# A change to a kernel

A Trainium2 kernel in Tile for eight cores. Each change is traced through the code before it is run; then its result is given, and at the end why.

## The reference

~~~python
import numpy as np
import jax
import jax.numpy as jnp
def _softmax(x, axis=-1):
    return jax.nn.softmax(x, axis=axis)
def _gelu(x):
    return jax.nn.gelu(x, approximate=True)
def _silu(x):
    return jax.nn.silu(x)
def _sigmoid(x):
    return jax.nn.sigmoid(x)
def _layernorm(x, axis=-1, eps=1e-05):
    m = jnp.mean(x, axis=axis, keepdims=True)
    v = jnp.var(x, axis=axis, keepdims=True)
    return (x - m) / jnp.sqrt(v + eps)
def _scatter_add(tgt, idx, src, axis=0):
    return tgt.at[idx].add(src)
def _segment_sum(src, seg, n):
    return jax.ops.segment_sum(src, seg, n)
kernel_name = 'mk_adaln_ffn_d1_seqx_r4_00b0e8'
def setup_float32(seed: int=0):
    np.random.seed(seed)
    _w = jnp.asarray
    def _rec_inputs():
        import jax
        import jax.numpy as jnp
        _rk = jax.random.key(0)
        x = -0.000125 + 0.9999 * jax.random.normal(jax.random.fold_in(_rk, 1), (32, 64, 1024), jnp.float32)
        _lenS = 64 - jax.random.randint(jax.random.fold_in(_rk, 7), (32,), 0, max(1, 64 // 4) + 1, jnp.int32)
        _lenS2 = 64 - jax.random.randint(jax.random.fold_in(_rk, 8), (32,), 0, max(1, 64 // 4) + 1, jnp.int32)
        cond_128 = 0.0061147 + 1.02565 * jax.random.normal(jax.random.fold_in(_rk, 11), (32, 128), jnp.float32)
        fside_S_0 = -0.022604 + 0.987366 * jax.random.normal(jax.random.fold_in(_rk, 12), (64,), jnp.float32)
        return (x, cond_128, fside_S_0)
    x, cond_128, fside_S_0 = _rec_inputs()
    def _L0_cond_setup():
        import jax, jax.numpy as jnp
        import numpy as np
        from jax import lax
        N, C_IN, L = (32, 64, 1024)
        C_OUT, K, GROUPS = (64, 9, 4)
        C_DIM, PAD, STRIDE = (128, 4, 1)
        key = jax.random.key(0)
        k1, k2, k3, k4, k5 = jax.random.split(key, 5)
        x = jax.random.normal(k1, (N, C_IN, L), dtype=jnp.float32)
        c = jax.random.normal(k2, (N, C_DIM), dtype=jnp.float32)
        weight = jax.random.normal(k3, (C_OUT, C_IN // GROUPS, K), dtype=jnp.float32)
        c_weight = jax.random.normal(k4, (C_OUT, C_DIM), dtype=jnp.float32)
        bias = jax.random.normal(k5, (C_OUT,), dtype=jnp.float32)
        return {'x': x, 'c': c, 'weight': weight, 'c_weight': c_weight, 'bias': bias}
    _L0_cond_all = _L0_cond_setup()
    _L0_cond_in = {k: v for k, v in _L0_cond_all.items() if k in ('weight', 'c_weight')}
    del _L0_cond_all
    def _L0_ffn_setup():
        import jax, jax.numpy as jnp
        import numpy as np
        SCALE = 16.0 / 8.0
        key = jax.random.key(0)
        ks = jax.random.split(key, 6)
        B, S, IN, OUT, E, R = (4, 512, 1024, 1024, 4, 8)
        x = jax.random.normal(ks[0], (B, S, IN), dtype=jnp.float32)
        W = jax.random.normal(ks[1], (OUT, IN), dtype=jnp.float32) * 0.02
        b = jax.random.normal(ks[2], (OUT,), dtype=jnp.float32) * 0.02
        A = jax.random.normal(ks[3], (E, R, IN), dtype=jnp.float32) * 0.02
        Bm = jax.random.normal(ks[4], (E, OUT, R), dtype=jnp.float32) * 0.02
        Wr = jax.random.normal(ks[5], (E, IN), dtype=jnp.float32) * 0.02
        return {'x': x, 'W': W, 'b': b, 'A': A, 'Bm': Bm, 'Wr': Wr}
    _L0_ffn_all = _L0_ffn_setup()
    _L0_ffn_in = {k: v for k, v in _L0_ffn_all.items() if k in ('W', 'b', 'A', 'Bm', 'Wr')}
    del _L0_ffn_all
    return {'x': x, 'cond_128': cond_128, 'fside_S_0': fside_S_0, 'L0_cond_weight': _L0_cond_in['weight'], 'L0_cond_c_weight': _L0_cond_in['c_weight'], 'L0_ffn_W': _L0_ffn_in['W'], 'L0_ffn_b': _L0_ffn_in['b'], 'L0_ffn_A': _L0_ffn_in['A'], 'L0_ffn_Bm': _L0_ffn_in['Bm'], 'L0_ffn_Wr': _L0_ffn_in['Wr']}
def reference_float32(x, cond_128, fside_S_0, L0_cond_weight, L0_cond_c_weight, L0_ffn_W, L0_ffn_b, L0_ffn_A, L0_ffn_Bm, L0_ffn_Wr):
    import jax
    import jax.numpy as jnp
    def _L0_cond_ref(x, c, weight, c_weight, bias):
        import jax, jax.numpy as jnp
        import numpy as np
        from jax import lax
        N, C_IN, L = (32, 64, 1024)
        C_OUT, K, GROUPS = (64, 9, 4)
        C_DIM, PAD, STRIDE = (128, 4, 1)
        out = lax.conv_general_dilated(x, weight, window_strides=(STRIDE,), padding=[(PAD, PAD)], dimension_numbers=('NCH', 'OIH', 'NCH'), feature_group_count=GROUPS)
        ctx = jnp.einsum('nd,od->no', c, c_weight)
        out = out + ctx[:, :, None] + bias[None, :, None]
        return out
    def _L0_ffn_ref(x, W, b, A, Bm, Wr):
        import jax, jax.numpy as jnp
        import numpy as np
        SCALE = 16.0 / 8.0
        base_out = jnp.einsum('bsi,oi->bso', x, W) + b
        gates = jax.nn.softmax(jnp.einsum('bsi,ei->bse', x, Wr), axis=-1)
        proj_r = jnp.einsum('bsi,eri->bser', x, A)
        lora_out = jnp.einsum('bser,eor->bseo', proj_r, Bm)
        lora_mix = jnp.einsum('bse,bseo->bso', gates * SCALE, lora_out)
        return base_out + lora_mix
    x = x + _L0_ffn_ref(_L0_cond_ref(x, cond_128, L0_cond_weight, L0_cond_c_weight, fside_S_0), L0_ffn_W, L0_ffn_b, L0_ffn_A, L0_ffn_Bm, L0_ffn_Wr)
    return x
_drawn_inputs = setup_float32
def setup_float32(seed=0):
    import zlib
    import numpy as np
    out = dict(_drawn_inputs(seed))
    spreads = {}
    factors = {'L0_ffn_b': 30.598}
    for name, (base, spread) in spreads.items():
        noise = np.random.default_rng([zlib.crc32(name.encode()), seed]).standard_normal(out[name].shape)
        drawn = base * np.exp(spread * noise) if base else spread * noise
        out[name] = jnp.asarray(drawn.astype(out[name].dtype))
    for name, factor in factors.items():
        out[name] = (out[name] * factor).astype(out[name].dtype)
    return out
def setup_inputs():
    return {k: jnp.asarray(v).astype(jnp.bfloat16) for k, v in setup_float32(0).items()}
def reference(**inputs):
    out = reference_float32(**{k: v.astype(jnp.float32) for k, v in inputs.items()})
    return jax.tree.map(lambda v: v.astype(jnp.bfloat16), out)
~~~

## The kernel

This version passes the check below.

~~~python
import numpy as np
import ml_dtypes
import concourse.bass as bass
from concourse import mybir
from concourse.libnrt import (
    PhysicalAddress,
    get_dma_mask_from_physical,
    logical_to_physical_core_id,
)
BF = mybir.dt.bfloat16
F32 = mybir.dt.float32
ACTF = mybir.ActivationFunctionType
ALU = mybir.AluOpType
AX = mybir.AxisListType
POOL = mybir.EngineType.Pool
SP = mybir.EngineType.SP
L = 1024
LB = 1032
GROUPS = [list(range(8))]
NARM = 256
CW = 256
def input_shard_spec():
    pair = ("core_a", "core_b")
    every = ("core_a", "core_b", "hbm")
    return {
        "x": (pair, None, None),
        "cond_128": (every, None),
        "L0_ffn_W": ("hbm", None),
        "L0_ffn_b": ("hbm",),
        "L0_ffn_Bm": (None, "hbm", None),
    }
def route(arm, rank):
    dst = logical_to_physical_core_id(
        arm.logical - arm.logical % 8 + rank, arm.node_id_4, trn_type="TRN2")
    pa = PhysicalAddress.from_phys(dst)
    return dict(pid=pa.pnc, routing_id=pa.rid,
                dma_engine_mask=get_dma_mask_from_physical(arm.pa.phys, dst))
def kernel(tc, ins, outs):
    with tc.manual_schedule():
        build(tc, ins, outs)
def build(tc, ins, outs):
    nc = tc.nc
    x, cond, side = ins["x"], ins["cond_128"], ins["fside_S_0"]
    cw, ccw = ins["L0_cond_weight"], ins["L0_cond_c_weight"]
    W, b, A, Bm, Wr = (ins["L0_ffn_" + k] for k in ("W", "b", "A", "Bm", "Wr"))
    out = outs[0]
    consts = np.zeros((128, 160), dtype=np.float32)
    consts[:, :128] = np.eye(128)
    for p in range(128):
        g = p // 16 % 2
        consts[p, 128 + 16 * g:144 + 16 * g] = 1.0
    ctab = nc.inline_tensor(consts.astype(ml_dtypes.bfloat16), name="ctab")
    with tc.tile_pool(name="sb", bufs=1) as sb, \
            tc.tile_pool(name="ps", bufs=1, space=bass.MemoryType.PSUM) as ps:
        cst = sb.tile([128, 160], BF, name="cst")
        wn = sb.tile([64, 144], BF, name="wn")
        xs = [sb.tile([128, 2, LB], BF, name=f"xs{t}") for t in range(2)]
        xr = [sb.tile([128, 2, 512], BF, name=f"xr{s}") for s in range(2)]
        sm = sb.tile([64, 128], BF, name="sm")
        cnd = sb.tile([4, 128], BF, name="cnd")
        srow = sb.tile([128, 64], BF, name="srow")
        ones = sb.tile([128, 128], BF, name="ones")
        ga_n = sb.tile([36, L], BF, name="ga_n")
        b_n = sb.tile([128, 4, 4, 8], BF, name="b_n")
        bt = sb.tile([128, 512], BF, name="bt")
        wnat = [sb.tile([128, L], BF, name=f"wnat{i}") for i in range(4)]
        wz = sb.tile([128, 256], BF, name="wz")
        wdup = sb.tile([64, 11, 2, 16], BF, name="wdup")
        mk32 = sb.tile([128, 2], F32, name="mk32")
        prp = [sb.tile([128, 128], BF, name=f"prp{i}") for i in range(4)]
        yT = [sb.tile([128, 8, 2, 2, 32], BF, name=f"yT{t}") for t in range(2)]
        yS = [sb.tile([128, 8, 128], BF, name=f"yS{t}") for t in range(2)]
        recv = [sb.tile([128, 8, CW], BF, name=f"rv{k}") for k in range(8)]
        nc.scalar.dma_start(out=wn[:], in_=cw.rearrange("o c k -> o (c k)"))
        nc.scalar.preload_act_table(ACTF.Exp)
        nc.gpsimd.dma_start(out=cst[:], in_=ctab[:, :])
        nc.gpsimd.dma_start(out=sm[:], in_=ccw[:, :])
        nc.gpsimd.dma_start(out=cnd[:], in_=cond[:, :])
        for t in range(2):
            flat = xs[t][:].rearrange("p n l -> p (n l)")
            for lo, hi in ((0, 4), (1027, LB + 4), (LB + 1027, 2 * LB)):
                nc.vector.memset(flat[:, lo:hi], 0.0)
        nc.vector.memset(wz[:], 0.0)
        nc.vector.memset(srow[:], 0.0)
        nc.vector.memset(ones[:], 1.0)
        nc.vector.memset(wdup[:, 0], 0.0)
        nc.vector.memset(wdup[:, 10], 0.0)
        nc.vector.memset(bt[:], 0.0)
        for i in range(4):
            nc.vector.memset(prp[i][:, 32:128], 0.0)
            nc.vector.memset(prp[i][:, 32:33], 1.0)
        for arm in tc.SwitchCoreId([SP], n=NARM):
            h = arm.logical % 2
            def load_x(t, n, gp):
                src = x[4 * h + 2 * t + n, gp * 32:gp * 32 + 32, :]
                nc.sync.dma_start(
                    out=xs[t][gp * 64:gp * 64 + 64, n, 4:1027],
                    in_=bass.AP(tensor=src.tensor, offset=src.offset,
                                ap=[[1, 2], [L, 32], [1, L - 1]]))
            def load_w(i):
                nc.sync.dma_start(out=wnat[i][:], in_=W[i * 128:(i + 1) * 128, :])
            def load_r(s):
                g = h ^ s
                nc.sync.dma_start(
                    out=xr[s][:],
                    in_=x[4 * g:4 * g + 4, :, h * 512:(h + 1) * 512]
                    .rearrange("(t n) c l -> (n c) t l", t=2))
            load_x(0, 0, 0)
            load_x(0, 0, 1)
            load_x(0, 1, 0)
            load_x(0, 1, 1)
            load_w(0)
            load_w(1)
            for n in range(2):
                for gp in range(2):
                    load_x(1, n, gp)
            load_r(0)
            load_r(1)
            load_w(2)
            load_w(3)
        nc.gpsimd.dma_start(out=srow[0:1, :], in_=side.rearrange("(a c) -> a c", a=1))
        nc.gpsimd.dma_start(out=b_n[:], in_=Bm.rearrange("e (p j) r -> p e j r", j=4))
        nc.gpsimd.dma_start(out=ga_n[0:32, :], in_=A.rearrange("e r i -> (e r) i"))
        nc.gpsimd.dma_start(out=ga_n[32:36, :], in_=Wr[:, :])
        with tc.collective(
            replica_groups=GROUPS, sems=10,
            shared_outs=[t_[:] for t_ in (*yS, *recv)],
        ) as cc:
            nc.gpsimd.dma_start(out=bt[32:33, :], in_=b.rearrange("(a c) -> a c", a=1))
            ident = cst[:, 0:128]
            misc = ps.tile([128, 512], F32, name="misc")
            def warm(n):
                for i in range(n):
                    nc.tensor.matmul(misc[:, 256:512], wz[:, 0:128], wz[:], start=True, stop=True)
            warm(9)
            wv = wn[:].rearrange("o (c k) -> o k c", k=9)
            nc.vector.tensor_copy(wdup[:, 1:10, 0, :], wv)
            nc.scalar.copy(wdup[:, 1:10, 1, :], wv)
            nc.vector.tensor_copy(mk32[:], cst[:, 128:160:16])
            pw = [ps.tile([128, 5, 32], F32, name=f"pw{i}", tag="bank", bufs=7) for i in range(2)]
            for d in range(10):
                for gp in range(2):
                    nc.tensor.matmul(
                        pw[d % 2][gp * 64:gp * 64 + 64, d // 2, :],
                        wdup[:, d:d + 2].rearrange("o s g c -> o (s g c)"),
                        cst[0:64, gp * 32:gp * 32 + 32], start=True, stop=True)
            t2 = sb.tile([128, 6, 4, 32], BF, name="t2")
            for r in range(4):
                m0 = r // 2
                src = pw[1 - r % 2]
                dst = t2[:, m0:m0 + 5, r, :]
                if r % 2 == 0:
                    nc.vector.tensor_tensor(
                        out=dst, in0=src[:],
                        in1=cst[:, 128:160].unsqueeze(1).to_broadcast([128, 5, 32]), op=ALU.mult)
                else:
                    for g in range(2):
                        nc.scalar.activation(
                            dst[:, :, 16 * g:16 * g + 16], src[:, :, 16 * g:16 * g + 16],
                            ACTF.Copy, scale=mk32[:, g:g + 1])
            smT = sb.tile([128, 68], BF, name="smT")
            beta = sb.tile([128, 4, 2, 32], F32, name="beta")
            def context():
                pm = ps.tile([128, 68], BF, name="pm", tag="bank", bufs=7)
                nc.tensor.transpose(pm[:, 64:68], cnd[:], cst[0:4, 0:4])
                nc.tensor.transpose(pm[:, 0:64], sm[:], cst[0:64, 0:64])
                nc.vector.tensor_copy(smT[:], pm[:])
            def bias():
                pb = ps.tile([128, 4, 64], F32, name="pb", tag="bank", bufs=7)
                nc.tensor.matmul(
                    pb[:], ones[:], srow[:].unsqueeze(1).to_broadcast([128, 4, 64]),
                    start=True, stop=False, skip_group_check=True)
                for n in range(4):
                    nc.tensor.matmul(
                        pb[:, n, :], smT[:, 64 + n:65 + n].to_broadcast([128, 128]), smT[:, 0:64],
                        start=False, stop=True, skip_group_check=True)
                nc.vector.tensor_copy(beta[:].rearrange("p n g c -> p n (g c)"), pb[:])
            prT = [sb.tile([128, 128], BF, name=f"prT{i}") for i in range(4)]
            gaT = sb.tile([128, 8, 36], BF, name="gaT")
            WT = sb.tile([128, 8, 4, 128], BF, name="WT")
            def conv_half(t, hh):
                pc = [ps.tile([128, 4, 2, 32], F32, name=f"pc{gp}", tag="bank", bufs=7)
                      for gp in range(2)]
                for n in range(2):
                    for m in (1, 2, 3, 4, 0, 5):
                        for gp in range(2):
                            r0, r1 = (0, 2) if m == 0 else (2, 4) if m == 5 else (0, 4)
                            o = 512 * hh + 2 * m
                            nc.tensor.matmul(
                                pc[gp][:, r0:r1, n, :],
                                xs[t][gp * 64:gp * 64 + 64, n, o:o + 509:4],
                                t2[gp * 64:gp * 64 + 64, m, r0:r1, :],
                                start=(m == 1), stop=(m == 5), skip_group_check=True)
                return pc
            def conv_evac(t, hh, pc):
                for gp in range(2):
                    nc.vector.tensor_tensor(
                        out=yT[t][:, 4 * hh:4 * hh + 4, :, gp, :], in0=pc[gp][:],
                        in1=beta[:, 2 * t:2 * t + 2, gp, :].unsqueeze(1)
                        .to_broadcast([128, 4, 2, 32]),
                        op=ALU.add)
            def pos(kt):
                o = 512 * (kt // 4) + kt % 4
                return slice(o, o + 509, 4)
            def wtrans(ot, engines):
                for i in range(2):
                    pt = ps.tile([128, 4, 128], BF, name="ptw", tag="bank", bufs=7)
                    for kt in range(4):
                        nc.tensor.transpose(pt[:, kt, :], wnat[ot][:, pos(4 * i + kt)], ident)
                    if engines[i] is nc.scalar:
                        nc.scalar.copy(WT[:, 4 * i:4 * i + 4, ot, :], pt[:])
                    else:
                        nc.vector.tensor_copy(WT[:, 4 * i:4 * i + 4, ot, :], pt[:])
            def router_weights():
                pg = ps.tile([128, 8, 36], BF, name="pga", tag="bank", bufs=7)
                for kt in range(8):
                    nc.tensor.transpose(pg[:, kt, :], ga_n[:, pos(kt)], cst[0:36, 0:36])
                nc.scalar.copy(gaT[:], pg[:])
            b_p = sb.tile([128, 4, 4, 8], BF, name="b_p")
            def lora_weights():
                pbt = ps.tile([128, 128], BF, name="pbt", tag="bank", bufs=7)
                nc.tensor.transpose(pbt[:], b_p[:].rearrange("p j e r -> p (j e r)"), ident)
                btv = bt[0:32, :].rearrange("k (p j) -> k j p", j=4)
                for j in range(4):
                    nc.scalar.activation(btv[:, j], pbt[32 * j:32 * j + 32, :], ACTF.Copy, scale=2.0)
            def ycol(tl, kt):
                t = tl // 2
                return yS[t][:, kt, :] if tl % 2 else yT[t][:, kt].rearrange("p n g c -> p (n g c)")
            def gates(tl):
                pg = misc[:, 40 * tl:40 * tl + 36]
                for kt in range(8):
                    nc.tensor.matmul(pg, ycol(tl, kt), gaT[:, kt, :], start=(kt == 0), stop=(kt == 7))
                nmx = sb.tile([128, 1], F32, name=f"nmx{tl}")
                nc.vector.tensor_reduce(out=nmx[:], in_=pg[:, 32:36], axis=AX.X, op=ALU.max, negate=True)
                ex = sb.tile([128, 4], F32, name=f"ex{tl}")
                sme = sb.tile([128, 1], F32, name=f"sme{tl}")
                nc.scalar.activation(ex[:], pg[:, 32:36], ACTF.Exp, bias=nmx[:], accum_out=sme[:])
                rs = sb.tile([128, 1], F32, name=f"rs{tl}")
                nc.vector.reciprocal(rs[:], sme[:])
                nc.vector.scalar_tensor_tensor(
                    out=prp[tl][:, 0:32].rearrange("p (e r) -> p e r", e=4),
                    in0=pg[:, 0:32].rearrange("p (e r) -> p e r", e=4), scalar=rs[:],
                    in1=ex[:].unsqueeze(2).to_broadcast([128, 4, 8]), op0=ALU.mult, op1=ALU.mult)
            def ptrans(tl):
                ppt = ps.tile([128, 128], BF, name="ppt", tag="bank", bufs=7)
                nc.tensor.transpose(ppt[:], prp[tl][:], ident)
                nc.vector.tensor_copy(prT[tl][:], ppt[:])
            pos_ = {}
            def base(k, mid=None):
                tl, c = k % 4, k // 4
                po = pos_[k] = ps.tile([128, CW], F32, name="po", tag="bank", bufs=7)
                for kt in range(8):
                    if kt == 6 and mid is not None:
                        ptrans(mid)
                    nc.tensor.matmul(
                        po[:], ycol(tl, kt),
                        WT[:, kt, c * 2:(c + 1) * 2, :].rearrange("p a c -> p (a c)"),
                        start=(kt == 0), stop=False)
            def fin(k):
                tl, c = k % 4, k // 4
                po = pos_.pop(k)
                nc.tensor.matmul(
                    po[:], prT[tl][:], bt[:, c * CW:(c + 1) * CW], start=False, stop=True)
                nc.vector.tensor_tensor(
                    out=recv[k][:, 0, :], in0=po[:],
                    in1=xr[tl % 2][:, tl // 2, c * CW:(c + 1) * CW], op=ALU.add)
            ov = out.rearrange("(p g t n) c l -> (n c) p g t l", g=2, t=2, n=2)
            def exchange(t, ks):
                for arm in tc.SwitchCoreId([POOL, SP] if ks else [POOL], n=NARM):
                    rank = arm.logical % 8
                    if rank == 0:
                        cc.wait_entry_barrier(synchronizes=[])
                    for k in ks:
                        tl, c = k % 4, k // 4
                        sem = cc.sems[2 + k]
                        if rank == 0:
                            cc.wait_inc(sem, 80, acquire=[recv[k][:]])
                            for h in range(2):
                                o = h * 512 + c * CW
                                nc.sync.dma_start(
                                    out=ov[:, :, h ^ (tl % 2), tl // 2, o:o + CW],
                                    in_=recv[k][:, h:8:2, :])
                        else:
                            cc.remote_dma(
                                recv[k][:, rank, :], recv[k][:, 0, :], remote_sem=sem,
                                **route(arm, 0))
                    if t is not None:
                        cc.remote_dma(
                            yS[t][:], yT[t][:].rearrange("p k n g c -> p k (n g c)"),
                            remote_sem=cc.sems[t], **route(arm, rank ^ 1))
                if t is not None:
                    cc.wait_inc(cc.sems[t], 16, acquire=[yS[t][:]])
            warm(1)
            context()
            warm(2)
            bias()
            warm(1)
            conv_evac(0, 0, conv_half(0, 0))
            conv_evac(0, 1, conv_half(0, 1))
            exchange(0, [])
            router_weights()
            wtrans(0, [nc.scalar, nc.vector])
            gates(0)
            nc.vector.tensor_copy(b_p[:], b_n[:].rearrange("p e j r -> p j e r"))
            wtrans(1, [nc.scalar, nc.vector])
            lora_weights()
            base(0, 0)
            fin(0)
            conv_evac(1, 0, conv_half(1, 0))
            gates(1)
            conv_evac(1, 1, conv_half(1, 1))
            exchange(1, [0])
            base(1, 1)
            fin(1)
            gates(2)
            wtrans(2, [nc.scalar, nc.scalar])
            base(2, 2)
            fin(2)
            wtrans(3, [nc.scalar, nc.scalar])
            gates(3)
            base(4)
            fin(4)
            base(3, 3)
            fin(3)
            for k in (5, 6, 7):
                base(k)
                fin(k)
            exchange(None, [1, 2, 4, 3, 5, 6, 7])
~~~

## The check

Each version is built for the chip and then run in the instruction-level simulator with its race detector on. The run must end, and the outputs must be finite and agree with the reference within bounds. A version can fail by a data race, a semaphore race, a deadlock, NaN or inf, wrong values, a read of memory that it has not written, or a refusal by the build. The simulator fills memory that was never written with NaN and refuses most reads of bytes that still belong to an earlier tile. Tile gives a tile its slot at its first write; tiles of one tag take their slots in the order in which the code first writes them, while other ready work may be reordered; a deadlock over slots is found when the kernel is built. The race detector takes semaphore waits and drains, with what follows from them, as order. Queue order serves between TensorE's matmuls and transposes, except in the row-tile case below; on another engine it does not order a compute instruction's write after an earlier compute instruction's read, whatever the distance. It also counts as data races, when nothing orders them, two engines on one PSUM bank and 32-partition quadrant, reads included; two matmuls from different row tiles of one tiling mode into one bank and quadrant; and two Pool instructions in which different Q7 cores both read or both write the same 16 partitions, the cores being counted from each operand's start partition. A wait on an engine's compute instruction covers its earlier compute instructions. Most reads of SBUF or PSUM bytes last written under another tensor's name are refused, padding included.

## Change 1, to the kernel above

~~~diff
--- before.py
+++ after.py
@@ -56,8 +56,7 @@
         wn = sb.tile([64, 144], BF, name="wn")
         xs = [sb.tile([128, 2, LB], BF, name=f"xs{t}") for t in range(2)]
         xr = [sb.tile([128, 2, 512], BF, name=f"xr{s}") for s in range(2)]
-        sm = sb.tile([64, 128], BF, name="sm")
-        cnd = sb.tile([4, 128], BF, name="cnd")
+        sm = sb.tile([128, 128], BF, name="sm")
         srow = sb.tile([128, 64], BF, name="srow")
         ones = sb.tile([128, 128], BF, name="ones")
         ga_n = sb.tile([36, L], BF, name="ga_n")
@@ -74,14 +73,15 @@
         nc.scalar.dma_start(out=wn[:], in_=cw.rearrange("o c k -> o (c k)"))
         nc.scalar.preload_act_table(ACTF.Exp)
         nc.gpsimd.dma_start(out=cst[:], in_=ctab[:, :])
-        nc.gpsimd.dma_start(out=sm[:], in_=ccw[:, :])
-        nc.gpsimd.dma_start(out=cnd[:], in_=cond[:, :])
         for t in range(2):
             flat = xs[t][:].rearrange("p n l -> p (n l)")
             for lo, hi in ((0, 4), (1027, LB + 4), (LB + 1027, 2 * LB)):
                 nc.vector.memset(flat[:, lo:hi], 0.0)
         nc.vector.memset(wz[:], 0.0)
+        nc.vector.memset(sm[:], 0.0)
         nc.vector.memset(srow[:], 0.0)
+        nc.gpsimd.dma_start(out=sm[0:64, :], in_=ccw[:, :])
+        nc.gpsimd.dma_start(out=sm[64:68, :], in_=cond[:, :])
         nc.vector.memset(ones[:], 1.0)
         nc.vector.memset(wdup[:, 0], 0.0)
         nc.vector.memset(wdup[:, 10], 0.0)
@@ -89,6 +89,14 @@
         for i in range(4):
             nc.vector.memset(prp[i][:, 32:128], 0.0)
             nc.vector.memset(prp[i][:, 32:33], 1.0)
+        def load_w(eng, i):
+            eng.dma_start(out=wnat[i][:], in_=W[i * 128:(i + 1) * 128, :])
+        def load_r(eng, h, s):
+            g = h ^ s
+            eng.dma_start(
+                out=xr[s][:],
+                in_=x[4 * g:4 * g + 4, :, h * 512:(h + 1) * 512]
+                .rearrange("(t n) c l -> (n c) t l", t=2))
         for arm in tc.SwitchCoreId([SP], n=NARM):
             h = arm.logical % 2
             def load_x(t, n, gp):
@@ -97,27 +105,16 @@
                     out=xs[t][gp * 64:gp * 64 + 64, n, 4:1027],
                     in_=bass.AP(tensor=src.tensor, offset=src.offset,
                                 ap=[[1, 2], [L, 32], [1, L - 1]]))
-            def load_w(i):
-                nc.sync.dma_start(out=wnat[i][:], in_=W[i * 128:(i + 1) * 128, :])
-            def load_r(s):
-                g = h ^ s
-                nc.sync.dma_start(
-                    out=xr[s][:],
-                    in_=x[4 * g:4 * g + 4, :, h * 512:(h + 1) * 512]
-                    .rearrange("(t n) c l -> (n c) t l", t=2))
             load_x(0, 0, 0)
             load_x(0, 0, 1)
             load_x(0, 1, 0)
             load_x(0, 1, 1)
-            load_w(0)
-            load_w(1)
+            load_w(nc.sync, 0)
+            load_w(nc.sync, 1)
             for n in range(2):
                 for gp in range(2):
                     load_x(1, n, gp)
-            load_r(0)
-            load_r(1)
-            load_w(2)
-            load_w(3)
+            load_r(nc.sync, h, 0)
         nc.gpsimd.dma_start(out=srow[0:1, :], in_=side.rearrange("(a c) -> a c", a=1))
         nc.gpsimd.dma_start(out=b_n[:], in_=Bm.rearrange("e (p j) r -> p e j r", j=4))
         nc.gpsimd.dma_start(out=ga_n[0:32, :], in_=A.rearrange("e r i -> (e r) i"))
@@ -132,7 +129,7 @@
             def warm(n):
                 for i in range(n):
                     nc.tensor.matmul(misc[:, 256:512], wz[:, 0:128], wz[:], start=True, stop=True)
-            warm(9)
+            warm(10)
             wv = wn[:].rearrange("o (c k) -> o k c", k=9)
             nc.vector.tensor_copy(wdup[:, 1:10, 0, :], wv)
             nc.scalar.copy(wdup[:, 1:10, 1, :], wv)
@@ -145,7 +142,7 @@
                         wdup[:, d:d + 2].rearrange("o s g c -> o (s g c)"),
                         cst[0:64, gp * 32:gp * 32 + 32], start=True, stop=True)
             t2 = sb.tile([128, 6, 4, 32], BF, name="t2")
-            for r in range(4):
+            def toeplitz(r):
                 m0 = r // 2
                 src = pw[1 - r % 2]
                 dst = t2[:, m0:m0 + 5, r, :]
@@ -161,19 +158,18 @@
             smT = sb.tile([128, 68], BF, name="smT")
             beta = sb.tile([128, 4, 2, 32], F32, name="beta")
             def context():
-                pm = ps.tile([128, 68], BF, name="pm", tag="bank", bufs=7)
-                nc.tensor.transpose(pm[:, 64:68], cnd[:], cst[0:4, 0:4])
-                nc.tensor.transpose(pm[:, 0:64], sm[:], cst[0:64, 0:64])
-                nc.vector.tensor_copy(smT[:], pm[:])
+                pm = ps.tile([128, 128], BF, name="pm", tag="bank", bufs=7)
+                nc.tensor.transpose(pm[:], sm[:], ident)
+                nc.vector.tensor_copy(smT[:], pm[:, 0:68])
             def bias():
                 pb = ps.tile([128, 4, 64], F32, name="pb", tag="bank", bufs=7)
-                nc.tensor.matmul(
-                    pb[:], ones[:], srow[:].unsqueeze(1).to_broadcast([128, 4, 64]),
-                    start=True, stop=False, skip_group_check=True)
                 for n in range(4):
                     nc.tensor.matmul(
                         pb[:, n, :], smT[:, 64 + n:65 + n].to_broadcast([128, 128]), smT[:, 0:64],
-                        start=False, stop=True, skip_group_check=True)
+                        start=True, stop=False, skip_group_check=True)
+                nc.tensor.matmul(
+                    pb[:], ones[:], srow[:].unsqueeze(1).to_broadcast([128, 4, 64]),
+                    start=False, stop=True, skip_group_check=True)
                 nc.vector.tensor_copy(beta[:].rearrange("p n g c -> p n (g c)"), pb[:])
             prT = [sb.tile([128, 128], BF, name=f"prT{i}") for i in range(4)]
             gaT = sb.tile([128, 8, 36], BF, name="gaT")
@@ -284,17 +280,28 @@
                             cc.remote_dma(
                                 recv[k][:, rank, :], recv[k][:, 0, :], remote_sem=sem,
                                 **route(arm, 0))
+                    if t == 1 and rank != 0:
+                        load_w(nc.gpsimd, 2)
+                        load_w(nc.gpsimd, 3)
                     if t is not None:
                         cc.remote_dma(
                             yS[t][:], yT[t][:].rearrange("p k n g c -> p k (n g c)"),
                             remote_sem=cc.sems[t], **route(arm, rank ^ 1))
+                    if t == 0:
+                        load_r(nc.gpsimd, rank % 2, 1)
+                    if t == 0 and rank == 0:
+                        load_w(nc.gpsimd, 2)
+                        load_w(nc.gpsimd, 3)
                 if t is not None:
                     cc.wait_inc(cc.sems[t], 16, acquire=[yS[t][:]])
             warm(1)
+            toeplitz(0)
+            toeplitz(1)
+            toeplitz(3)
             context()
-            warm(2)
+            toeplitz(2)
+            warm(1)
             bias()
-            warm(1)
             conv_evac(0, 0, conv_half(0, 0))
             conv_evac(0, 1, conv_half(0, 1))
             exchange(0, [])
~~~

### Trace

1. The hunks in order.
 - `sm` grows from [64,128] to [128,128] and `cnd` goes.
 - The `sm`/`cnd` loads move behind a new `nc.vector.memset(sm[:], 0.0)` and now fill `sm[0:64]` and `sm[64:68]`.
 - `load_w` and `load_r` become outer functions that take an engine.
 - The SP arm keeps W tiles 0 and 1 and `load_r(nc.sync, h, 0)`. It drops `load_r(1)`, `load_w(2)` and `load_w(3)`.
 - `warm(9)` becomes `warm(10)`.
 - The loop over `r` becomes `toeplitz(r)`.
 - `context()` makes one transpose into `pm` [128,128].
 - `bias()` swaps the order of its matmuls and changes their `start`/`stop` flags on `pb`.
 - `exchange` gains Pool loads of `xr[1]`, `wnat[2]` and `wnat[3]`.
 - The main sequence calls `toeplitz` 0, 1, 3, 2 around `context()`, with one warm fewer there.

2. Does every byte of `sm` read by `transpose(pm[:], sm[:], ident)` have a writer under that name? The memset writes all 128 partitions. The DMAs then overwrite 0-63 from `ccw` [64,128] and 64-67 from the core's `cond` shard (32 rows over 8 cores gives [4,128]). Partitions 68-127 stay zero. The writes overlap the memset, and these are tile accesses whose order Tile derives and guards with semaphores, so the DMAs follow the memset and the transpose follows both. No read of `cnd` remains. Closed by `nc.vector.memset(sm[:], 0.0)`.

3. Is the single transpose legal and equivalent? `sm` is bf16 [128,128], `ident` is `cst[:, 0:128]`, and the output is bf16 [128,128], 256 bytes in one bank. The run is unit-step, even and word-aligned, so each element lands at its own address. Columns 0-63 become ccw transposed, columns 64-67 cond transposed. `smT` [128,68] receives `pm[:, 0:68]`, so the shapes agree. `smT[:, 64 + n:65 + n]` for n = 0..3 reads columns 64 to 67, the four cond rows. Equivalent.

4. Does `toeplitz` still write all of `t2` that `conv_half` reads? r = 0 and 1 give m0 = 0, slots 0-4; r = 2 and 3 give m0 = 1, slots 1-5. The conv reads m = 0 for r 0:2, m = 5 for r 2:4, and m = 1..4 for all r. All four calls come before the first `conv_half`. Source `pw[1 - r % 2]` is unchanged, and the last `pw` reader is now `toeplitz(2)`, after `pm` is written.

5. Can that delay deadlock the PSUM tag? First writes in order are pw0, pw1, pm, pb, pc0, pc1 (half 0), then pc0 (half 1): seven slots without a release. The eighth, pc1 of half 1, needs a released slot, for which that of `pw[0]` will do. That slot is read by r = 1 and 3, on ScalarE, and neither waits for anything in the conv. No cycle.

6. Do the moved loads reach their readers on every core?
 - `xr[1]`: `load_r(nc.gpsimd, rank % 2, 1)` runs in `exchange(0, [])` on every rank. `rank % 2` equals `arm.logical % 2` since rank is logical mod 8. Its first reader is `fin(1)`, later in the code.
 - `wnat[2]` and `wnat[3]`: rank 0 loads them in `exchange(0, [])`, ranks 1-7 under `if t == 1 and rank != 0`. Each core loads each tile once, before `wtrans(2)`.
 - `exchange(None, ...)` meets none of the new conditions.
 - The tiles have no earlier accessor, so no write follows a read. The copies are plain, which the Trainium skill's DMA page allows from GpSimd. How the builder balances completion counts between arms is not in the printed lines, so nothing is concluded from it.

7. Do the loads put a cycle in the exchange? On ranks 1-7 the order in `exchange(1, [0])` is send `recv[0]`, load twice, send `yS[1]`; the loads wait on no peer. Rank 0 has its loads in `exchange(0, [])`, before its wait of 80 on `cc.sems[2]`. The 80 is untouched: seven senders at 16 would make 112, but `route` passes an engine mask per destination, and 3 × 16 + 4 × 8 = 80 is one split that fits. No send or wait on a collective semaphore changes in number.

8. Now `bias()`. `pb` is [128,4,64] fp32: 1024 bytes, 256 columns of one 2 KiB bank, all four quadrants. Before, the one full-width matmul had `start=True`, and the four context matmuls followed with `start=False`, adding onto set bits. After, the loop runs first with `start=True` for each n. Question: does each start disturb the other n? The Trainium skill's PSUM page states that a `first_mm` matmul clears the written-bits of the whole bank over the quadrants it writes, whichever bytes it writes, leaving the data.

9. Trips by hand, bits per column:
 - n = 0 clears the bank, writes columns 0-63, sets 0-63.
 - n = 1 clears the bank, so 0-63 lose their bits; it writes and sets 64-127.
 - n = 2 clears again; set bits are 128-191.
 - n = 3 clears again; set bits are 192-255 only.

 The data of all four survives. Then `nc.tensor.matmul(pb[:], ones[:], srow...)` runs with `start=False`. Columns 192-255 have the bit and add: context plus side. Columns 0-191 have it clear and are overwritten with side alone.

10. Does anything restore the bits or stop this earlier? `stop` changes no bits. All five matmuls use 128 rows and 128 columns, so no row-tile conflict arises, and TensorE completes them in order. `skip_group_check=True` stands on every one, so the group check is bypassed. Every read of `pb` meets written, finite data. No refusal, race or NaN follows.

 `conv_half` also restarts inside one bank, `start=(m == 1)` for n = 0 then n = 1. There n = 0 is complete before n = 1 starts and nothing accumulates onto it afterwards; in `bias()` the side matmul does.

11. Is the loss large enough? `beta[:, 0:3]` lacks `ctx` for samples 0, 1 and 2 of each core. `ctx` is a sum of 128 products of unit normals, spread about 11. The conv sum has 16 × 9 = 144 such terms, spread about 12. So three quarters of the samples feed the FFN an input missing a term as large as the conv itself, a constant along each channel's row. That passes through W and the softmax gates directly into the output, far outside a bf16 tolerance.

12. Weighing. The loads, the merged transpose, the reordered Toeplitz steps and the slots close. The one fault found is the four `start=True` matmuls sharing a bank ahead of an accumulating full-width matmul. It holds on every schedule and raises no error, so the forecast is a run that ends with finite outputs that disagree with the reference.

Verdict before the run: it gives wrong values (chance of passing: 4 in 100).

### Result

The version gave wrong values.

~~~text
AssertionError: relative error 5.788200e-01 > 2e-2
assert 0.5788199866183787 < 0.02
~~~

## Trying a fix

Steps 8 and 9 found it: each `start=True` in `bias()` clears the bits of the whole `pb` bank, so the side matmul overwrites samples 0 to 2. That lost context gives the 5.788200e-01 against 2e-2. Only n = 0 may start; side can stay last.

~~~diff
--- before.py
+++ after.py
@@ -167,5 +167,5 @@
                     nc.tensor.matmul(
                         pb[:, n, :], smT[:, 64 + n:65 + n].to_broadcast([128, 128]), smT[:, 0:64],
-                        start=True, stop=False, skip_group_check=True)
+                        start=(n == 0), stop=False, skip_group_check=True)
                 nc.tensor.matmul(
                     pb[:], ones[:], srow[:].unsqueeze(1).to_broadcast([128, 4, 64]),
~~~

After n = 0 clears the bank, n = 1 to 3 find clear bits in their own columns, overwrite and set them. The side matmul then finds all 256 columns set and adds. No tile, slot or semaphore count changes. The small risks are a `start=False` write onto columns not yet written in `pb`, and a smaller value fault in the moved loads that the large error hid; the run reported no race or deadlock. Chance of passing: 95 in 100.

The patched version passed the check.

The pass confirms that confining `start=True` to n = 0 cures the fault in the simulator; the patched version was not run on a chip. It adds no order and gives up nothing of the change: the side matmul stays last, and the merged transpose, the `toeplitz` order and the moved loads remain. The value fault that the forecast feared in those loads did not show. No other printed place needs the same mend.

## Why change 1 failed

The Trainium skill's PSUM page gives the deciding rule: a matmul that starts a group clears the written-bits of the whole 2 KiB bank over the quadrants it writes, and leaves the data. Before the change, the full-width `srow` matmul was the only one in `bias()` with `start=True` and came first, so no later clear could undo it. The page's rule is measured on trn2, so a chip would be expected to return the same wrong numbers without an error; not run.

The trace in hindsight. The forecast before the run of the change was right, by the real cause. Steps 8 and 9 decided it, and both hold. Step 1's "one warm fewer" holds for calls only: the warm matmuls in the main sequence fall from four to two, which does not touch `pb`. Recounted: 4 × 64 × 4 bytes is 1024; 16 × 9 = 144 conv terms against 128 context terms; 3 × 16 + 4 × 8 = 80.

Step 7's split of 80 was a guess at the engine masks, and step 6 left the arms' counts open. The patched version keeps both the loads and the 80, so the total and the arms' counts hold in the simulator, though the split itself is not printed. It also keeps the merged transpose and the `toeplitz` order of steps 2 to 5.

To carry over. When matmuls that share a PSUM bank and quadrants are reordered, replay the written-bits over the whole bank after each `start=True`, and check which columns a later `start=False` matmul still adds to.
